# A change to a kernel

A Trainium2 kernel in raw Bass. Each change is traced through the code before it is run; then its result is given, and at the end why.

## The inputs

The reference program's inputs, by name, type and shape:

~~~text
L0_attn_x: float32 [1, 1024, 256]
L0_attn_wq: float32 [256, 2048]
L0_attn_w_down: float32 [256, 128]
L0_attn_w_up: float32 [128, 4096]
L0_attn_wo: float32 [2048, 256]
L0_ffn_router_w: float32 [64, 256]
L0_ffn_w1: float32 [64, 96, 256]
L0_ffn_v1: float32 [64, 96, 256]
L0_ffn_w2: float32 [64, 96, 256]
L0_c: float32 [1, 256]
L0_wmod: float32 [256, 1536]
L1_attn_ln_gamma: float32 [256]
L1_attn_ln_beta: float32 [256]
L1_attn_expand: float32 [1088, 256]
L1_attn_project: float32 [256, 512]
L1_attn_pos_mult: float32 []
L1_ffn_gate_w: float32 [8, 256]
L1_ffn_expert_wg: float32 [8, 352, 256]
L1_ffn_expert_wd: float32 [8, 256, 176]
L1_ffn_shared_wg: float32 [704, 256]
L1_ffn_shared_wd: float32 [256, 352]
L1_c: float32 [1, 256]
L1_wmod: float32 [256, 1536]
~~~

## The kernel

This version passes the check below. Parts that the changes do not touch are left out, as marked.

~~~python
from contextlib import ExitStack
import concourse.bass as bass
from concourse import mybir
F32 = mybir.dt.float32
F32R = mybir.dt.float32r
BF16 = mybir.dt.bfloat16
ALU = mybir.AluOpType
ACT = mybir.ActivationFunctionType
AX = mybir.AxisListType.X
P = 128
T = 1024
NT = T // P
D = 256
KD = D // P
H = 16
DH = 128
LAG = 7
QLAG = 3
# ... lines 19 to 31 left out
def wait_pos(eng, sem, count):
    if not isinstance(count, int) or count > 0:
        eng.wait_ge(sem, count)
def finish_modulation(dve, m, gneg, gsign, step):
    dve.tensor_scalar(m[:, :, 1, :], m[:, :, 1, :], 1.0, None, ALU.add).then_inc(step, 1)
    dve.tensor_scalar(gneg[:], m[:, :, 2, :], -1.0, 0.25, ALU.mult, ALU.max).then_inc(step, 1)
    dve.tensor_scalar(gsign[:], m[:, :, 2, :], 0.0, 2.0, ALU.is_ge, ALU.mult).then_inc(step, 1)
    dve.wait_ge(step, 3)
    dve.tensor_tensor(gneg[:], gneg[:], m[:, :, 2, :], ALU.max).then_inc(step, 1)
    dve.wait_ge(step, 4)
    dve.scalar_tensor_tensor(m[:, :, 2, :], gsign[:], -1.0, gneg[:], ALU.add, ALU.mult).then_inc(step, 1)
def modulation(nc, src, cst, late, modv, s_col, x_res, load_sem, norm_sems, stats, mv):
    with ExitStack() as ctx:
        c_col = ctx.enter_context(nc.sbuf_tensor("c_col", [P, 2, KD], F32))
        s_wide = ctx.enter_context(nc.sbuf_tensor("s_wide", [P, KD, P], F32))
        wmod = ctx.enter_context(nc.sbuf_tensor("wmod", [P, KD, 6 * D], F32))
        gneg = ctx.enter_context(nc.sbuf_tensor("gneg", [P, 2, D], F32))
        gsign = ctx.enter_context(nc.sbuf_tensor("gsign", [P, 2, D], F32))
        ps = [ctx.enter_context(nc.psum_tensor(f"mod_ps{i}", [P, 512], F32)) for i in range(3)]
        c_loaded, wmod_loaded, const_loaded = (nc.alloc_semaphore(n) for n in ("c_loaded", "wmod_loaded", "const_loaded"))
        silu_done, wide_done, mod_ready, mod_copied, gate_step = (
            nc.alloc_semaphore(n) for n in ("silu_done", "wide_done", "mod_ready", "mod_copied", "gate_step"))
        with nc.Block() as block:
            @block.sync
            def _(sp):
# ... lines 57 to 59 left out
                sp.dma_start(wmod[:], src["L0_wmod"].rearrange("(k p) n -> p k n", p=P)).then_inc(wmod_loaded, 16)
                sp.dma_start(x_res[:], src["L0_attn_x"].rearrange("o (n p) d -> p (o n) d", p=P)).then_inc(load_sem, 16)
                for dst, name in cst:
                    sp.dma_start(dst, src[name]).then_inc(const_loaded, 16)
                for dst, name, loaded in late:
                    sp.dma_start(dst, src[name]).then_inc(loaded, 16)
# ... lines 66 to 68 left out
            def _(act):
                act.wait_ge(c_loaded, 32)
                act.activation(s_col[:], c_col[:], ACT.Silu).then_inc(silu_done, 1)
            @block.tensor
            def _(pe):
                pe.wait_ge(wmod_loaded, 16)
                pe.wait_ge(wide_done, KD)
                for n in range(3):
                    for k in range(KD):
                        mm = pe.matmul(ps[n][:], s_wide[:, k, :], wmod[:, k, n * 512:(n + 1) * 512], start=(k == 0), stop=(k == KD - 1))
                    mm.then_inc(mod_ready, 1)
            @block.vector
            def _(dve):
                dve.wait_ge(silu_done, 1)
                for k in range(KD):
                    dve.tensor_copy(s_wide[:, k, :], s_col[:, 0, k:k + 1].to_broadcast([P, P])).then_inc(wide_done, 1)
                dve.wait_ge(load_sem, 16)
                for t in range(NT):
# ... lines 87 to 95 stand in the diff
            nc.alloc_semaphore("ln_" + n) for n in ("stats", "mv", "std", "rstd", "z", "h", "turned", "copied", "copied_k1", "cols"))
        self.norms = self.turns = self.folded = 0
def tile_stats(dve, sems, norm, x_t, stats, mv, t):
    dve.bn_stats(stats[:, t, :], x_t).then_inc(sems.stats, 1)
    dve.wait_ge(sems.stats, norm * NT + t + 1)
    dve.bn_aggr(mv[:, t, :], stats[:, t, :]).then_inc(sems.mv, 1)
def norm_tiles(nc, tag, sems, x, scale, shift, h, mv, eps_col, hT=None, ident=None, loads=None, next_stats=None):
    with ExitStack() as ctx:
# ... lines 104 to 106 left out
        ps = [ctx.enter_context(nc.psum_tensor(f"{tag}_ps{i}", [P, 512], F32)) for i in range(4)]
        norms, turns = sems.norms, sems.turns
        with nc.Block() as block:
# ... lines 110 to 114 left out
            def _(dve):
                for t in range(NT):
                    dve.scalar_tensor_tensor(z[:, t, :], x[:, t, :], mv[:, t, 0:1], scale, ALU.subtract, ALU.mult).then_inc(sems.z, 1)
# ... lines 118 to 121 left out
                for t in range(NT):
                    dve.wait_ge(sems.z, (norms - sems.folded) * NT + t + 1)
                    dve.scalar_tensor_tensor(h[:, t, :], z[:, t, :], rstd[:, t:t + 1], shift, ALU.mult, ALU.add).then_inc(sems.h, 1)
# ... lines 125 to 128 left out
            def _(act):
                act.activation(std[:], mv[:, :, 1], ACT.Sqrt, bias=eps_col[:]).then_inc(sems.std, 1)
# ... lines 131 to 147 left out
def norm_turned(nc, tag, sems, x, scale, shift, hT, mv, ident, eps_col, loads=None):
    with ExitStack() as ctx:
# ... lines 150 to 152 left out
        cols = ctx.enter_context(nc.sbuf_tensor(f"{tag}_cols", [P, 2, KD], F32))
        ps = [[ctx.enter_context(nc.psum_tensor(f"{tag}_ps{k}{i}", [P, 512], F32)) for i in range(2)] for k in range(KD)]
# ... lines 155 to 204 left out
def latent(nc, hT, ckvT, ckv, w_down, ident):
    with ExitStack() as ctx:
        ps = [ctx.enter_context(nc.psum_tensor(f"lat_ps{i}", [P, 512], F32)) for i in range(4)]
        lat_ready, lat_copied, turned, ckv_copied = (nc.alloc_semaphore("lat_" + n) for n in ("ready", "copied", "turned", "ckv_copied"))
        with nc.Block() as block:
            @block.tensor
            def _(pe):
# ... lines 212 to 215 left out
                for c in range(2):
# ... lines 217 to 219 left out
                    mm.then_inc(turned, 1)
            @block.vector
            def _(dve):
                for c in range(2):
                    dve.wait_ge(lat_ready, c + 1)
                    dve.tensor_copy(ckvT[:, c * 512:(c + 1) * 512], ps[c][:]).then_inc(lat_copied, 1)
            @block.scalar
            def _(act):
                for c in range(2):
                    act.wait_ge(turned, c + 1)
                    act.activation(ckv[:, 4 * c:4 * c + 4, :], ps[2 + c][:].rearrange("p (n l) -> p n l", n=4), ACT.Copy).then_inc(ckv_copied, 1)
def attention0(nc, src, hT, ckvT, ckv, outT, wv_t, wo, late_loaded, rope, rope_loaded, ident, ident_b, mask_b):
    with ExitStack() as ctx:
        def sb(name, shape, dt=F32):
# ... lines 234 to 249 stand in the diff
        sems = []
        def sem(n):
# ... lines 252 to 259 stand in the diff
        t_copied = [sem("t_copied0"), sem("t_copied1")]
        pv_done, o_copied, pool_steps = sem("pv_done"), sem("o_copied"), sem("pool_steps")
        wov_ready, wov_copied = sem("wov_ready"), sem("wov_copied")
        wq_d = src["wq_split"].rearrange("(k p) n -> p k n", p=P)
        wk_d = src["w_k"]
        def scores_view(slot, i):
            w = (i + 1) * P
            if w <= 512:
                return s_ps[slot][:, 0:1, 0:w], [(0, 0, w)]
            return s_ps[slot][:, 0:2, 0:w // 2], [(0, 0, w // 2), (1, w // 2, w)]
        def steps(eng, step):
# ... lines 271 to 276 left out
            for i in range(NT):
                step(H - 1, i, (H - 1) % 2)
            for i in range(3):
                step(H, i, H % 2)
        def at(h, i, u):
            if i < 0:
                h, i, u = h - 1, i + NT, 1 - u
            if i >= NT:
                h, i, u = h + 1, i - NT, 1 - u
# ... lines 286 to 298 stand in the diff
                    for b in range(2):
# ... lines 300 to 330 stand in the diff
                        for bank, lo, hi in parts:
                            top = max(hi, 2 * P)
                            for m, (q, k) in enumerate(((qk_hi, qk_hi), (qk_hi, qk_lo), (qk_lo, qk_hi))):
                                mm = pe.matmul(s_ps[i % 2][:, bank, 0:top - lo], q[u][:, 0, i * P:(i + 1) * P], k[u][:, 1, lo:top],
                                               start=(m == 0), stop=(m == 2 and hi < (i + 1) * P), skip_group_check=True)
# ... lines 336 to 341 stand in the diff
                            before = g - 2 if j == 0 else hp * 4 + tp - 4
                            wait_pos(pe, t_copied[j], before)
                            for kb in range(4 * j, min(4 * j + 4, tp + 1)):
                                mm = pe.transpose(t_ps[j][:, (kb % 4) * P:(kb % 4 + 1) * P],
                                                  probs[tp % 4][:, kb * P:(kb + 1) * P], ident[:])
                            mm.then_inc(t_ready[j], 1)
# ... lines 348 to 368 stand in the diff
                        pe.wait_ge(wov_copied, n - 3)
                    for v in range(2):
                        mm = pe.matmul(s_ps[n // 2 % 2][:, n % 2, v * D:(v + 1) * D], wv_t[:, 2 * n + v, :], wo[:, 2 * n + v, :],
                                       start=(v == 0), stop=True, skip_group_check=True)
                    mm.then_inc(wov_ready, 1)
                pe.wait_ge(wov_copied, H // 2)
# ... lines 375 to 393 stand in the diff
                    if real(h1):
                        dve.wait_ge(exp_done, g)
                        dve.reciprocal(rinv[:, t1 % 4:t1 % 4 + 1], rowsum[:, t1 % 4:t1 % 4 + 1]).then_inc(recip_done, 1)
                    if real(h):
                        dve.wait_ge(s_ready, g + 1)
                        dve.tensor_reduce(nmax[:, i % 4:i % 4 + 1], scores_view(i % 2, i)[0], mybir.AxisListType.XY, ALU.max,
                                          negate=True).then_inc(max_done, 1)
                    if real(hp) and tp >= 4:
                        dve.wait_ge(t_ready[1], hp * 4 + tp - 3)
                        wait_pos(dve, pv_done, g - 3)
                        w = tp - 3
                        dve.tensor_copy(probsT[tp % 2][:, 4:4 + w, :], t_ps[1][:, 0:w * P].rearrange("p (a c) -> p a c", a=w))\
                           .then_inc(t_copied[1], 1)
# ... lines 407 to 432 stand in the diff
                        w = min(tp + 1, 4)
                        act.activation(probsT[tp % 2][:, 0:w, :], t_ps[0][:, 0:w * P].rearrange("p (a c) -> p a c", a=w),
                                       ACT.Copy).then_inc(t_copied[0], 1)
                    if real(h):
                        act.wait_ge(max_done, g + 1)
                        view, parts = scores_view(i % 2, i)
# ... lines 439 to 479 stand in the diff
    with ExitStack() as ctx:
        wo_hi, wo_lo = (ctx.enter_context(nc.sbuf_tensor(f"wo_{n}", [P, H, D], F32R)) for n in ("hi", "lo"))
        o_hi, o_lo = ([ctx.enter_context(nc.sbuf_tensor(f"o_{n}{i}", [P, H, P], F32R)) for i in range(2)] for n in ("hi", "lo"))
        part = [ctx.enter_context(nc.sbuf_tensor(f"wo_part{i}", [P, D], F32)) for i in range(2)]
        ps = [ctx.enter_context(nc.psum_tensor(f"wo_ps{i}", [P, 512], F32)) for i in range(2)]
        y_ready, gated, added, hi_done, lo_done = (nc.alloc_semaphore("wo_" + n) for n in ("ready", "gated", "added", "hi_done", "lo_done"))
        def tile(t):
            return outT[:, :, t * P:(t + 1) * P]
        with nc.Block() as block:
# ... lines 489 to 492 left out
            def _(act):
                act.activation(wo_hi[:], wo[:], ACT.Copy).then_inc(hi_done, 1)
                for t in range(1, NT):
                    if t >= 3:
                        act.wait_ge(y_ready, t - 1)
                    act.activation(o_hi[t % 2][:], tile(t), ACT.Copy).then_inc(hi_done, 1)
# ... lines 499 to 533 left out
def route0(nc, loaded, rw, ones_b, before_b, tok_id, wmod, s_col, mod1, hT, h_stored, info, place, posT, ident):
    with ExitStack() as ctx:
        def sb(name, shape, dt=F32):
            return ctx.enter_context(nc.sbuf_tensor(name, shape, dt))
        def sem(n):
            return nc.alloc_semaphore("r0_" + n)
        s_wide = sb("s_wide1", [P, KD, P])
        mod_ps = [ctx.enter_context(nc.psum_tensor(f"mod1_ps{i}", [P, 512], F32)) for i in range(3)]
# ... lines 542 to 547 left out
        ps = [ctx.enter_context(nc.psum_tensor(f"r_ps{i}", [P, 512], F32)) for i in range(4)]
# ... lines 549 to 636 left out
class ExpertLoads0:
    RING = 4
    def __init__(self, nc, ctx, src, ident):
        def sb(name, shape, dt=F32):
            return ctx.enter_context(nc.sbuf_tensor(name, shape, dt))
        self.src, self.ident = src, ident
# ... lines 643 to 645 left out
        self.slot_c, self.own = sb("slot_c", [P, C0]), sb("e_own", [P, 3 * EPB])
        self.w_ready = [nc.alloc_semaphore(f"e0_w_ready{i}") for i in range(self.RING)]
        self.const_ready, self.y_ready = nc.alloc_semaphore("e0_const_ready"), nc.alloc_semaphore("e0_y_ready")
# ... lines 649 to 655 left out
def experts0(nc, src, load, norm_sems, stats, mv, h_rows, place, info, slot_c, own, posT, mod1, gate, x_res):
    with ExitStack() as ctx:
        def sb(name, shape, dt=F32):
            return ctx.enter_context(nc.sbuf_tensor(name, shape, dt))
        def sem(n):
            return nc.alloc_semaphore("e0_" + n)
        w_up, w_dn, sel, c_col = load.w_up, load.w_dn, load.sel, load.c_col
        w_ready, const_ready, y_ready = load.w_ready, load.const_ready, load.y_ready
# ... lines 664 to 675 left out
        gneg, gsign = sb("gneg1", [P, 2, D]), sb("gsign1", [P, 2, D])
# ... lines 677 to 688 left out
        def real(b):
            return 0 <= b < NSB
# ... lines 691 to 693 left out
        with nc.Block() as block:
# ... lines 695 to 699 left out
            def _(pe):
# ... lines 701 to 705 left out
                for b in STEPS:
# ... lines 707 to 741 left out
                    if real(b - 3):
                        pe.wait_ge(lo_done, b - 2)
                        pe.wait_ge(back_done, 2 * b - 4)
                        for t in range(NT):
                            for y in (y_hi, y_lo):
                                mm = pe.matmul(sum_ps[:, t // 2, t % 2, :], back[(b - 3) % 4][:, t * P:(t + 1) * P], y[(b - 3) % 2][:],
                                               start=(b == 3 and t % 2 == 0 and y is y_hi), stop=(b == NSB + 2 and y is y_lo),
                                               skip_group_check=True)
# ... lines 750 to 833 left out
def project1(nc, w_loaded, pos_loaded, w, pm, hT, qT, kT, value, catT, bias, mask_b):
    VAL, PRE = EXP1 - D, EXP1
    with ExitStack() as ctx:
        def sb(name, shape, dt=F32):
            return ctx.enter_context(nc.sbuf_tensor(name, shape, dt))
        def sem(n):
            return nc.alloc_semaphore("p1_" + n)
# ... lines 841 to 843 left out
        ps = [ctx.enter_context(nc.psum_tensor(f"p1_ps{i}", [P, 512], F32)) for i in range(8)]
        h_hi, h_lo = sb("h2_hi", [P, KD, T], F32R), sb("h2_lo", [P, KD, T], F32R)
        w_hi, w_lo = sb("expand_hi", [P, KD, 2 * EXP1], F32R), sb("expand_lo", [P, KD, 2 * EXP1], F32R)
        w_v = w[:, :, 6 * QK1:]
        pos_abs, pos_ln, pos_step = (sem(n) for n in ("pos_abs", "pos_ln", "pos_step"))
        hi_done, lo_done, qk_hi = (sem(n) for n in ("hi_done", "lo_done", "qk_hi"))
        qk_ready, qk_copied, v_ready, v_gate, v_done, l_ready, l_gate, l_done = (
            sem(n) for n in ("qk_ready", "qk_copied", "v_ready", "v_gate", "v_done", "l_ready", "l_gate", "l_done"))
# ... lines 852 to 941 left out
def attend1(nc, src, weights, norm_sems, stats, mv, qT, kT, value, catT, bias, hm, gate, x_res, ident):
    with ExitStack() as ctx:
        def sb(name, shape, dt=F32):
            return ctx.enter_context(nc.sbuf_tensor(name, shape, dt))
        def sem(n):
            return nc.alloc_semaphore("a1_" + n)
        proj = sb("proj1", [P, 4, D])
        s_sb = [sb(f"s1_{i}", [P, T]) for i in range(2)]
        probs = [sb(f"probs1_{i}", [P, T]) for i in range(3)]
        probsT = [sb(f"probs1T{i}", [P, NT, P]) for i in range(2)]
# ... lines 952 to 955 left out
        o_ps = ctx.enter_context(nc.psum_tensor("o1_ps", [P, 512], F32))
        y_ps = ctx.enter_context(nc.psum_tensor("y1_ps", [P, 512], F32))
        w_loaded, s_ready, biased, max_done, exp_done, recip_done, norm_done, pv_done, o_copied, y_ready, y_step, added = (
# ... lines 959 to 962 left out
        parts = [[(0, 0, (i + 1) * P)] if i < 4 else [(0, 0, (i + 1) * P // 2), (1, (i + 1) * P // 2, (i + 1) * P)] for i in range(NT)]
# ... lines 964 to 1068 left out
def route1(nc, loaded, rw, hT, combT_hi, combT_lo, h_hi, h_lo, ident):
    with ExitStack() as ctx:
        def sb(name, shape, dt=F32):
            return ctx.enter_context(nc.sbuf_tensor(name, shape, dt))
# ... lines 1073 to 1078 left out
        ps = ctx.enter_context(nc.psum_tensor("r1_ps", [P, 512], F32))
        turn_ps = [ctx.enter_context(nc.psum_tensor(f"r1_turn_ps{i}", [P, 512], F32)) for i in range(2)]
        logits_ready, shifted_done, exp_done, step_done, split_done, comb_done, comb_turned, comb_hi, comb_lo = (
            nc.alloc_semaphore("r1_" + n) for n in ("logits_ready", "shifted_done", "exp_done", "step_done", "split_done", "comb_done", "comb_turned", "comb_hi", "comb_lo"))
# ... lines 1083 to 1086 left out
        with nc.Block() as block:
# ... lines 1088 to 1115 left out
            def _(dve):
# ... lines 1117 to 1148 left out
                for j in range(2):
                    dve.wait_ge(comb_hi, j + 1)
                    cols = slice(j * 512, (j + 1) * 512)
                    dve.tensor_tensor(combT_lo[0:NE1, cols], turn_ps[j][0:NE1, :], combT_hi[0:NE1, cols], ALU.subtract).then_inc(comb_lo, 1)
class ExpertWeights1:
    def __init__(self, nc, ctx, src):
        def sb(name, shape, dt=F32):
            return [ctx.enter_context(nc.sbuf_tensor(f"{name}{i}", shape, dt)) for i in range(2)]
        self.src = src
# ... lines 1158 to 1160 left out
        self.ready = [nc.alloc_semaphore(f"w1_ready{i}") for i in range(2)]
        self.up_hi, self.up_split, self.dn_split = (nc.alloc_semaphore("w1_" + n) for n in ("up_hi", "up_split", "dn_split"))
    def load(self, sp, c, b):
# ... lines 1164 to 1171 left out
def experts1(nc, weights, h_hi, h_lo, combT_hi, combT_lo, gate, x_res, out):
    with ExitStack() as ctx:
        def sb(name, shape, dt=F32):
            return ctx.enter_context(nc.sbuf_tensor(name, shape, dt))
        def sem(n):
            return nc.alloc_semaphore("e1_" + n)
        UNITS, W = 2, T // 2
        wd, wu_hi, wu_lo, wd_hi, wd_lo = weights.wd, weights.wu_hi, weights.wu_lo, weights.wd_hi, weights.wd_lo
        w_ready, up_split, dn_split = weights.ready, weights.up_split, weights.dn_split
# ... lines 1181 to 1198 left out
        def real(c):
            return not isinstance(c, int) or 0 <= c < NC1
        with nc.Block() as block:
# ... lines 1202 to 1232 left out
            def _(pe):
                def product(out, b, g, toks):
                    for k in range(KD):
                        cols = slice((2 * k + g) * P, (2 * k + g + 1) * P)
# ... lines 1237 to 1239 left out
                def step(c, b):
                    if real(c):
                        pe.wait_ge(up_split, c + 1)
                        for q in range(UNITS):
                            toks = slice(q * W, (q + 1) * W)
                            unit = UNITS * c + q
# ... lines 1246 to 1253 left out
                    if real(c - 1):
                        first, last = isinstance(c, int) and c == 1, isinstance(c, int) and c == NC1
# ... lines 1256 to 1265 left out
            def _(act):
                def step(c, b):
                    if not real(c):
                        return
                    for q in range(UNITS + 1):
# ... lines 1271 to 1275 left out
                        if q >= 1:
                            act.wait_ge(act_done, n)
                            wait_pos(act, dn_done, c - 1)
                            act.activation(a_hi[b][:, (q - 1) * W:q * W], act_w[(q - 1) % 2][:], ACT.Copy).then_inc(hi_done, 1)
                steps(act, step)
            @block.vector
            def _(dve):
                def step(c, b):
                    if not real(c):
                        return
                    for q in range(UNITS + 1):
                        n = UNITS * c + q
                        if q < UNITS:
# ... lines 1289 to 1291 left out
                            dve.tensor_tensor(glu[q % 2][:], sil[q % 2][:], bank(b, q, 1)[:], ALU.mult).then_inc(glu_done, 1)
                        if q >= 1:
                            cols = slice((q - 1) * W, q * W)
                            dve.wait_ge(hi_done, n)
                            dve.tensor_tensor(a_lo[b][:, cols], act_w[(q - 1) % 2][:], a_hi[b][:, cols], ALU.subtract).then_inc(lo_done, 1)
                        if q < UNITS:
# ... lines 1298 to 1300 left out
                            dve.tensor_tensor(act_w[q % 2][:], glu[q % 2][:], bank(b, q, 2)[:], ALU.mult).then_inc(act_done, 1)
                steps(dve, step)
                dve.wait_ge(dn_done, NC1)
                for q in range(NT // 2):
                    dve.tensor_tensor(part[:, q], sum_ps[:, q], gate.unsqueeze(1).to_broadcast([P, 2, D]), ALU.mult).then_inc(gated, 1)
                dve.wait_ge(gated, NT // 2)
                for q in range(2, NT // 2):
                    x = x_res[:, 2 * q:2 * q + 2, :]
                    dve.tensor_tensor(x, x, part[:, q], ALU.add).then_inc(added_late, 1)
def rest(nc, src, norm_sems, stats, mv, x_res, row, modv, s_col, ident, mask_b, eps_col, out, stop):
# ... lines 1311 to 1316 stand in the diff
        h_rows = nc.dram_tensor("h1_rows", (T, D), F32).ap()
        with ExitStack() as routing:
            h = routing.enter_context(nc.sbuf_tensor("h1", [P, NT, D], F32))
            hT = routing.enter_context(nc.sbuf_tensor("h1T", [P, KD, T], F32))
            rw = routing.enter_context(nc.sbuf_tensor("rw", [P, KD, E0], F32))
            ones_b, before_b = (routing.enter_context(nc.sbuf_tensor(n, [P, P], BF16)) for n in ("ones_b", "before_b"))
            tok_id = routing.enter_context(nc.sbuf_tensor("tok_id", [P, NT, 2], BF16))
            wmod = routing.enter_context(nc.sbuf_tensor("wmod1", [P, KD, 6 * D], F32))
            loaded, h_stored = nc.alloc_semaphore("r0_loaded"), nc.alloc_semaphore("r0_h_stored")
            norms = norm_sems.norms
            def loads(sp):
                for dst, name in ((rw, "router_t"), (ones_b, "ones_b"), (before_b, "before_b"), (tok_id, "tok_id"), (wmod, "wmod1_p")):
                    sp.dma_start(dst[:], src[name]).then_inc(loaded, 16)
                load.constants(sp)
                for t in range(NT):
                    sp.wait_ge(norm_sems.h, norms * NT + t + 1)
                    sp.dma_start(h_rows[t * P:(t + 1) * P, :], h[:, t, :]).then_inc(h_stored, 16)
# ... lines 1334 to 1341 stand in the diff
        def sb(name, shape, dt=F32):
            return ctx.enter_context(nc.sbuf_tensor(name, shape, dt))
        weights = ExpertWeights1(nc, ctx, src)
        layer1(nc, src, norm_sems, stats, mv, x_res, row, ident, mask_b, eps_col, weights)
        if stop < 4:
            return
        h_hi, h_lo = sb("h3_hi", [P, KD, T], F32R), sb("h3_lo", [P, KD, T], F32R)
        combT_hi, combT_lo = sb("combT_hi", [P, T], F32R), sb("combT_lo", [P, T], F32R)
        rw = sb("rw1", [P, KD, E1])
        with nc.sbuf_tensor("h3T", [P, KD, T], F32) as hT:
            rw_loaded = nc.alloc_semaphore("r1_loaded")
            norm_turned(nc, "ln4", norm_sems, x_res, row(1, 4), row(1, 3), hT, mv, ident, eps_col,
                        lambda sp: sp.dma_start(rw[:], src["gate_t"]).then_inc(rw_loaded, 16))
            route1(nc, rw_loaded, rw, hT, combT_hi, combT_lo, h_hi, h_lo, ident)
        experts1(nc, weights, h_hi, h_lo, combT_hi, combT_lo, row(1, 5), x_res, out)
def layer1(nc, src, norm_sems, stats, mv, x_res, row, ident, mask_b, eps_col, weights):
    with ExitStack() as ctx:
        def sb(name, shape, dt=F32):
            return ctx.enter_context(nc.sbuf_tensor(name, shape, dt))
        rows = sb("ln_rows", [P, 2, D])
        hm, hT, mv2 = sb("hm", [P, NT, D]), sb("h2T", [P, KD, T]), sb("mv2", [P, NT, 2])
# ... lines 1363 to 1365 left out
        rows_loaded, w_loaded, pos_loaded = (nc.alloc_semaphore("p1_" + n) for n in ("rows_loaded", "w_loaded", "pos_loaded"))
        def load_rows(sp):
            sp.dma_start(rows[:, 0, :], src["ln_gamma"].to_broadcast([P, D])).then_inc(rows_loaded, 16)
            sp.dma_start(rows[:, 1, :], src["ln_beta"].to_broadcast([P, D])).then_inc(rows_loaded, 16)
            sp.dma_start(w[:], src["expand_t"]).then_inc(w_loaded, 16)
            sp.dma_start(pm[:], src["pos_mult"].to_broadcast([P, 1])).then_inc(pos_loaded, 16)
            sp.dma_start(bias[:], src["rel"]).then_inc(pos_loaded, 16)
            sp.wait_ge(rows_loaded, 32)
        norm_tiles(nc, "ln2", norm_sems, x_res, row(1, 1), row(1, 0), hm, mv, eps_col, loads=load_rows, next_stats=(stats, mv2))
        norm_turned(nc, "ln3", norm_sems, hm, rows[:, 0, :], rows[:, 1, :], hT, mv2, ident, eps_col)
        project1(nc, w_loaded, pos_loaded, w, pm, hT, qT, kT, value, catT, bias, mask_b)
        attend1(nc, src, weights, norm_sems, stats, mv, qT, kT, value, catT, bias, hm, row(1, 2), x_res, ident)
def store(nc, x, out):
    with nc.semaphore("stored") as stored, nc.Block() as block:
        @block.sync
        def _(sp):
            sp.dma_start(out.rearrange("o (n p) d -> p (o n) d", p=P), x[:]).then_inc(stored, 16)
            sp.wait_ge(stored, 16)
def build(nc, src, out, stop=99):
    with ExitStack() as ctx:
# ... lines 1386 to 1392 stand in the diff
        s_col = sb("s_col", [P, 2, KD])
        stats, mv = sb("stats", [P, NT, 6]), sb("mv", [P, NT, 2])
# ... lines 1395 to 1408 stand in the diff
                ckv = first.enter_context(nc.sbuf_tensor("ckv", [P, NT, P], F32))
                wv_t = first.enter_context(nc.sbuf_tensor("wv_t", [P, H, P], F32))
                modulation(nc, src, consts + [(w_down[:], "w_down_p")],
                           [(wo[:], "wo_p", late_loaded), (wv_t[:], "wv_t", late_loaded), (rope[:], "rope", rope_loaded)],
                           modv, s_col, x_res, x_loaded, norm_sems, stats, mv)
                norm_turned(nc, "ln0", norm_sems, x_res, row(0, 1), row(0, 0), hT, mv, ident, eps_col)
                latent(nc, hT, ckvT, ckv, w_down, ident)
                done_sems = attention0(nc, src, hT, ckvT, ckv, outT, wv_t, wo, late_loaded, rope, rope_loaded, ident, ident_b, mask_b)
            output0(nc, done_sems, norm_sems, stats, mv, outT, wo, row(0, 2), x_res)
        if stop > 1:
            rest(nc, src, norm_sems, stats, mv, x_res, row, modv, s_col, ident, mask_b, eps_col, out, stop)
        if stop < 4:
            store(nc, x_res, out)
def laid_out(inputs):
    import numpy as np
    a = {k: np.ascontiguousarray(v) for k, v in inputs.items()}
    f32 = np.float32
    wq = a["L0_attn_wq"].reshape(D, H, DH // 2, 2).transpose(0, 1, 3, 2).reshape(D, H * DH)
    wup = a["L0_attn_w_up"].reshape(P, H, 2, DH)
    wk = wup[:, :, 0].reshape(P, H, DH // 2, 2).transpose(0, 1, 3, 2).reshape(P, H * DH)
# ... lines 1429 to 1437 stand in the diff
        "L0_attn_x": a["L0_attn_x"], "wq_split": wq, "w_k": wk, "wv_t": wup[:, :, 1].transpose(2, 1, 0),
        "wo_p": a["L0_attn_wo"].reshape(H, DH, D).transpose(1, 0, 2),
        "w_down_p": a["L0_attn_w_down"].reshape(KD, P, P).transpose(1, 0, 2),
        "L0_c": a["L0_c"], "L1_c": a["L1_c"], "L0_wmod": a["L0_wmod"], "wmod1_p": a["L1_wmod"].reshape(KD, P, 6 * D).transpose(1, 0, 2),
        "rope": table, "ident": np.eye(P, dtype=f32), "ident_b": np.eye(P).astype(bf),
        "mask_b": np.where(upper, -3e38, 0.0).astype(bf), "eps": np.full((P, 1), EPS, f32),
    }
    experts, slots = np.arange(P), np.arange(SLOTS)
    w1 = np.stack([a["L0_ffn_w1"], a["L0_ffn_v1"]]).reshape(2, E0, F0, KD, P)
    out |= {
        "router_t": a["L0_ffn_router_w"].reshape(E0, KD, P).transpose(2, 1, 0),
        "ones_b": np.ones((P, P)).astype(bf), "before_b": upper.astype(bf),
        "slot_c": np.tile(np.arange(C0, dtype=f32), (P, 1)),
# ... lines 1451 to 1475 left out
def kernel(**inputs):
# ... lines 1477 to 1481 left out
    src = {n: nc.dram_tensor(f"in_{n}", a.shape, _mybir.dt.from_np(a.dtype), kind="ExternalInput").ap() for n, a in arrays.items()}
# ... lines 1483 to 1486 left out
~~~

## The check

Each version is built for the chip and then run in the instruction-level simulator with its race detector on. The run must end, and the outputs must be finite and agree with the reference within bounds. A version can fail by a data race, a semaphore race, a deadlock, NaN or inf, wrong values, a read of memory that it has not written, or a refusal by the build. The simulator fills memory that was never written with NaN and refuses most reads of bytes that still belong to an earlier tile.

## Change 1, to the kernel above

~~~diff
--- before.py
+++ after.py
@@ -87,9 +87,9 @@
                     tile_stats(dve, norm_sems, norm_sems.norms, x_res[:, t, :], stats, mv, t)
                 for n in range(3):
                     dve.wait_ge(mod_ready, n + 1)
-                    dve.tensor_copy(modv[:, 0, n * 512:(n + 1) * 512], ps[n][:]).then_inc(mod_copied, 1)
+                    dve.tensor_copy(modv[0][:, n * 512:(n + 1) * 512], ps[n][:]).then_inc(mod_copied, 1)
                 dve.wait_ge(mod_copied, 3)
-                finish_modulation(dve, modv[:, 0].rearrange("p (a b d) -> p a b d", a=2, b=3), gneg, gsign, gate_step)
+                finish_modulation(dve, modv[0][:].rearrange("p (a b d) -> p a b d", a=2, b=3), gneg, gsign, gate_step)
 class NormSems:
     def __init__(self, nc):
         self.stats, self.mv, self.std, self.rstd, self.z, self.h, self.turned, self.copied, self.copied_k1, self.cols = (
@@ -234,16 +234,18 @@
             return ctx.enter_context(nc.sbuf_tensor(name, shape, dt))
         def ps(name):
             return ctx.enter_context(nc.psum_tensor(name, [P, 512], F32))
-        w_q = [sb(f"w_q{b}", [P, KD, DH]) for b in range(2)]
-        w_k = [sb(f"w_k{b}", [P, DH]) for b in range(2)]
+        w_qk = [sb(f"w_qk{b}", [P, KD + 1, DH]) for b in range(2)]
+        w_hi = [sb(f"w_hi{b}", [P, KD + 1, DH], F32R) for b in range(2)]
+        w_lo = [sb(f"w_lo{b}", [P, KD + 1, DH], F32R) for b in range(2)]
+        hT_hi, hT_lo = sb("hT_hi", [P, KD, T], F32R), sb("hT_lo", [P, KD, T], F32R)
+        ckvT_hi, ckvT_lo = sb("ckvT_hi", [P, T], F32R), sb("ckvT_lo", [P, T], F32R)
         qk_hi = [sb(f"qk_hi{b}", [P, 2, T], F32R) for b in range(2)]
         qk_lo = [sb(f"qk_lo{b}", [P, 2, T], F32R) for b in range(2)]
-        rope_a = [sb(f"rope_a{b}", [P, 2, DH]) for b in range(2)]
-        rope_b = [sb(f"rope_b{b}", [P, 2, DH]) for b in range(2)]
-        rope_r = [sb(f"rope_r{b}", [P, 2, DH]) for b in range(4)]
-        turned = [sb(f"turned{b}", [P, 2, P]) for b in range(2)]
-        probs = [sb(f"probs{b}", [P, T]) for b in range(4)]
-        probsT = [sb(f"probsT{b}", [P, NT, P]) for b in range(2)]
+        probs = [sb(f"probs{b}", [P, (5 + b) * P]) for b in range(4)]
+        rope_a = [hT[:, 0, b * 512:(b + 1) * 512] for b in range(2)]
+        rope_b = [hT[:, 1, b * 512:(b + 1) * 512] for b in range(2)]
+        rope_r = [ckvT[:, b * 512:(b + 1) * 512] for b in range(2)]
+        probsT = [wv_t[:, b * NT:(b + 1) * NT, :] for b in range(2)]
         nmax, rowsum, rinv = sb("nmax", [P, 4]), sb("rowsum", [P, 4]), sb("rinv", [P, 4])
         s_ps = [ctx.enter_context(nc.psum_tensor(f"s_ps{b}", [P, 2, 512], F32)) for b in range(2)]
         t_ps, o_ps, pj_ps = [ps("t_ps0"), ps("t_ps1")], ps("o_ps"), ps("pj_ps")
@@ -252,8 +254,9 @@
             sems.append(nc.alloc_semaphore("a0_" + n))
             return sems[-1]
         w_ready = [sem("w_ready0"), sem("w_ready1")]
-        proj_done, ab_done, rope_done, qk_turned, qk_copied, qk_split = (
-            sem(n) for n in ("proj_done", "ab_done", "rope_done", "qk_turned", "qk_copied", "qk_split"))
+        x_hi, x_lo, x_lo1, w_hi_done, w_split = (sem(n) for n in ("x_hi", "x_lo", "x_lo1", "w_hi_done", "w_split"))
+        proj_done, ab_done, rope_done, qk_hi_done, qk_split = (
+            sem(n) for n in ("proj_done", "ab_done", "rope_done", "qk_hi_done", "qk_split"))
         s_ready, max_done, exp_done, recip_done, norm_done = (
             sem(n) for n in ("s_ready", "max_done", "exp_done", "recip_done", "norm_done"))
         t_ready = [sem("t_ready0"), sem("t_ready1")]
@@ -286,13 +289,21 @@
             return h, i, u, h * NT + i
         def real(h):
             return not isinstance(h, int) or 0 <= h < H
+        def unit(h, i, u):
+            if i < 0:
+                h, i, u = h - 1, i + NT, 1 - u
+            return h + 1, 1 - u, i // 2, 4 * (h + 1) + i // 2
+        def coming(h):
+            return not isinstance(h, int) or 1 <= h < H
+        def half(j):
+            return slice(j // 2 * 512, (j // 2 + 1) * 512)
         with nc.Block() as block:
             @block.sync
             def _(sp):
                 def load(h, b):
-                    wait_pos(sp, proj_done, NT * (h - 1))
-                    sp.dma_start(w_q[b][:], wq_d[:, :, bass.ds(h * DH, DH)]).then_inc(w_ready[b], 16)
-                    sp.dma_start(w_k[b][:], wk_d[:, bass.ds(h * DH, DH)]).then_inc(w_ready[b], 16)
+                    wait_pos(sp, w_split, h - 1)
+                    sp.dma_start(w_qk[b][:, 0:KD, :], wq_d[:, :, bass.ds(h * DH, DH)]).then_inc(w_ready[b], 16)
+                    sp.dma_start(w_qk[b][:, KD, :], wk_d[:, bass.ds(h * DH, DH)]).then_inc(w_ready[b], 16)
                 load(0, 0)
                 load(1, 1)
                 with sp.Fori(1, H // 2) as pair:
@@ -300,31 +311,25 @@
                         load(2 * pair + b, b)
             @block.tensor
             def _(pe):
-                def project(h, i, u, n):
+                def project(h, u, j, n):
                     wait_pos(pe, ab_done, n)
-                    pe.wait_ge(w_ready[u], 16 * h + 32 - 16 * u)
-                    for k in range(KD):
-                        pe.matmul(pj_ps[:, 0:DH], hT[:, k, i * P:(i + 1) * P], w_q[u][:, k, :],
-                                  start=(k == 0), stop=(k == KD - 1))
-                    pe.matmul(pj_ps[:, DH:2 * DH], ckvT[:, i * P:(i + 1) * P], w_k[u][:],
-                              start=False, stop=True, skip_group_check=True).then_inc(proj_done, 1)
-                def turn_qk(n, b, g):
-                    pe.wait_ge(rope_done, n + 1)
-                    wait_pos(pe, o_copied, g - 3)
-                    wait_pos(pe, qk_copied, n)
-                    for j in range(2):
-                        mm = pe.transpose(o_ps[:, (2 + j) * P:(3 + j) * P], rope_r[b][:, j, :], ident[:])
-                    mm.then_inc(qk_turned, 1)
+                    if j == 0:
+                        pe.wait_ge(w_split, h + 1)
+                    parts = [(k, hT_hi[:, k, half(j)], hT_lo[:, k, half(j)]) for k in range(KD)]
+                    if j % 2:
+                        parts = [(KD, ckvT_hi[:, half(j)], ckvT_lo[:, half(j)])]
+                    for m, (k, x_h, x_l) in enumerate(parts):
+                        pe.matmul(pj_ps[:], w_hi[u][:, k, :], x_h, start=(m == 0), stop=False)
+                        pe.matmul(pj_ps[:], w_lo[u][:, k, :], x_h, start=False, stop=False)
+                        mm = pe.matmul(pj_ps[:], w_hi[u][:, k, :], x_l, start=False, stop=(m == len(parts) - 1))
+                    mm.then_inc(proj_done, 1)
                 def step(h, i, u):
                     g = h * NT + i
-                    hn, tn, un, n = at(h, i + LAG, u)
                     hp, tp, up, _ = at(h, i - 2, u)
                     hv, tv, _, _ = at(h, i - 3, u)
-                    hl = at(h, i + LAG - QLAG, u)[0]
-                    if real(hl):
-                        turn_qk(n - QLAG, (i + LAG - QLAG) % 4, g)
                     if real(h):
-                        pe.wait_ge(qk_split, g + (2 if i == 0 else 1))
+                        if i % 4 == 0:
+                            pe.wait_ge(qk_split, 4 * h + 2 + i // 2)
                         wait_pos(pe, exp_done, g - 1)
                         _, parts = scores_view(i % 2, i)
                         d0 = i * P
@@ -336,6 +341,10 @@
                         mm = pe.matmul(s_ps[i % 2][:, bank, d0 - lo:d0 - lo + P], ident_b[:], mask_b[:],
                                        start=False, stop=True, skip_group_check=True)
                         mm.then_inc(s_ready, 1)
+                    if i % 2:
+                        hn, un, j, n = unit(h, i, u)
+                        if coming(hn):
+                            project(hn, un, j, n)
                     if real(hp):
                         pe.wait_ge(norm_done, g - 1)
                         for j in range(tp // 4 + 1):
@@ -348,21 +357,23 @@
                     if real(hv):
                         pe.wait_ge(t_copied[0], g - 2)
                         wait_pos(pe, o_copied, g - 3)
-                        if real(hl):
-                            pe.wait_ge(qk_copied, n - QLAG + 1)
                         for kb in range(tv + 1):
                             if kb == 4:
                                 pe.wait_ge(t_copied[1], hv * 4 + tv - 3)
                             mm = pe.matmul(o_ps[:, 0:P], ckv[:, kb, :], probsT[tv % 2][:, kb, :],
                                            start=(kb == 0), stop=(kb == tv))
                         mm.then_inc(pv_done, 1)
-                    if real(hn):
-                        project(hn, tn, un, n)
                 for n in range(H // 2):
-                    if QLAG <= n < LAG:
-                        turn_qk(n - QLAG, (n - QLAG) % 4, 0)
-                    if n < LAG:
-                        project(0, n, 0, n)
+                    if 3 <= n < 7:
+                        if n == 3:
+                            pe.wait_ge(x_lo, 1)
+                        if n == 4:
+                            pe.wait_ge(x_lo, 2)
+                        if n == 5:
+                            pe.wait_ge(x_lo1, 1)
+                        if n == 6:
+                            pe.wait_ge(x_lo, 3)
+                        project(0, 0, n - 3, n - 3)
                     if n == 0:
                         pe.wait_ge(late_loaded, 32)
                     if n >= 4:
@@ -375,19 +386,19 @@
                 steps(pe, step)
             @block.vector
             def _(dve):
-                def rope_products(i, n, b):
+                def rope_first(j, n):
                     dve.wait_ge(proj_done, n + 1)
                     wait_pos(dve, rope_done, n - 1)
-                    x = pj_ps[:, 0:2 * DH].rearrange("p (a d) -> p a d", a=2)
-                    half, cos, sin = DH // 2, rope[:, 0, i], rope[:, 1, i]
-                    dve.tensor_tensor(rope_a[b][:].rearrange("p a (s d) -> p a s d", s=2), x.rearrange("p a (s d) -> p a s d", s=2),
-                                      cos.unsqueeze(2).to_broadcast([P, 2, 2, half]), ALU.mult)
-                    dve.scalar_tensor_tensor(rope_b[b][:, :, 0:half], x[:, :, half:DH], -1.0, sin, ALU.mult, ALU.mult)
-                    dve.tensor_tensor(rope_b[b][:, :, half:DH], x[:, :, 0:half], sin, ALU.mult).then_inc(ab_done, 1)
+                    dve.tensor_tensor(rope_a[j % 2], pj_ps[:], rope[:, 0, half(j)], ALU.mult)
+                    dve.tensor_tensor(rope_b[j % 2][0:P // 2], pj_ps[P // 2:P, :], rope[P // 2:P, 1, half(j)], ALU.mult)
+                def rope_second(j):
+                    dve.tensor_tensor(rope_b[j % 2][P // 2:P], pj_ps[0:P // 2, :], rope[0:P // 2, 1, half(j)], ALU.mult).then_inc(ab_done, 1)
+                def split_weights(h, u):
+                    dve.wait_ge(w_hi_done, h + 1)
+                    dve.scalar_tensor_tensor(w_lo[u][:, 0:KD, :], w_qk[u][:, 0:KD, :], DH ** -0.5, w_hi[u][:, 0:KD, :], ALU.mult, ALU.subtract)
+                    dve.tensor_tensor(w_lo[u][:, KD, :], w_qk[u][:, KD, :], w_hi[u][:, KD, :], ALU.subtract).then_inc(w_split, 1)
                 def step(h, i, u):
                     g = h * NT + i
-                    hn, tn, un, n = at(h, i + LAG, u)
-                    hl, tl, ul, nl = at(h, i + LAG - QLAG, u)
                     h1, t1, _, _ = at(h, i - 1, u)
                     hp, tp, up, _ = at(h, i - 2, u)
                     ho, to, _, _ = at(h, i - 3, u)
@@ -407,26 +418,47 @@
                     if real(ho):
                         dve.wait_ge(pv_done, g - 2)
                         dve.tensor_copy(outT[:, ho, to * P:(to + 1) * P], o_ps[:, 0:P]).then_inc(o_copied, 1)
-                    if real(hn):
-                        rope_products(tn, n, (i + LAG) % 2)
+                    if i % 2 == 0:
+                        hn, un, j, n = unit(h, i - 1, u)
+                        if coming(hn):
+                            rope_second(j)
+                    if i == 0 and coming(h + 1):
+                        split_weights(h + 1, 1 - u)
+                    if i % 2 == 1:
+                        hn, un, j, n = unit(h, i, u)
+                        if coming(hn):
+                            rope_first(j, n)
+                dve.wait_ge(x_hi, 1)
+                dve.tensor_tensor(hT_lo[:, :, half(0)], hT[:, :, half(0)], hT_hi[:, :, half(0)], ALU.subtract).then_inc(x_lo, 1)
+                split_weights(0, 0)
+                for c in range(2):
+                    dve.wait_ge(x_hi, 2 + 2 * c)
+                    dve.tensor_tensor(ckvT_lo[:, half(2 * c)], ckvT[:, half(2 * c)], ckvT_hi[:, half(2 * c)], ALU.subtract).then_inc(x_lo, 1)
+                dve.wait_ge(x_lo1, 1)
                 dve.wait_ge(rope_loaded, 16)
-                for n in range(LAG):
-                    rope_products(n, n, n % 2)
+                for j in range(4):
+                    rope_first(j, j)
+                    rope_second(j)
                 steps(dve, step)
             @block.scalar
             def _(act):
-                def copy_qk(i, u, n):
-                    act.wait_ge(qk_turned, n + 1)
-                    wait_pos(act, qk_split, n - 1)
-                    x = o_ps[:, 2 * P:4 * P].rearrange("p (a c) -> p a c", a=2)
-                    act.activation(qk_hi[u][:, :, i * P:(i + 1) * P], x, ACT.Copy)
-                    act.activation(turned[i % 2][:], x, ACT.Copy).then_inc(qk_copied, 1)
+                def high_qk(u, j, n):
+                    act.wait_ge(rope_done, n + 1)
+                    act.activation(qk_hi[u][:, j % 2, half(j)], rope_r[j % 2], ACT.Copy).then_inc(qk_hi_done, 1)
+                def high_weights(h, u):
+                    act.wait_ge(w_ready[u], 16 * h + 32 - 16 * u)
+                    wait_pos(act, proj_done, 4 * (h - 1))
+                    act.activation(w_hi[u][:, 0:KD, :], w_qk[u][:, 0:KD, :], ACT.Copy, scale=DH ** -0.5)
+                    act.activation(w_hi[u][:, KD, :], w_qk[u][:, KD, :], ACT.Copy).then_inc(w_hi_done, 1)
                 def step(h, i, u):
                     g = h * NT + i
-                    hl, tl, ul, nl = at(h, i + LAG - QLAG, u)
                     hp, tp, up, _ = at(h, i - 2, u)
-                    if real(hl):
-                        copy_qk(tl, ul, nl)
+                    if i % 2:
+                        hn, un, j, n = unit(h, i - 2, u)
+                        if coming(hn):
+                            high_qk(un, j, n)
+                    if i == 0 and coming(h + 1):
+                        high_weights(h + 1, 1 - u)
                     if real(hp):
                         act.wait_ge(t_ready[0], g - 1)
                         wait_pos(act, pv_done, g - 3)
@@ -439,41 +471,44 @@
                         out = probs[i % 4][:, 0:(i + 1) * P].rearrange("p (a c) -> p a c", a=len(parts))
                         act.activation(out, view, ACT.Exp, bias=nmax[:, i % 4:i % 4 + 1],
                                        accum_out=rowsum[:, i % 4:i % 4 + 1]).then_inc(exp_done, 1)
+                act.activation(hT_hi[:, :, half(0)], hT[:, :, half(0)], ACT.Copy).then_inc(x_hi, 1)
+                high_weights(0, 0)
+                act.activation(ckvT_hi[:, half(0)], ckvT[:, half(0)], ACT.Copy).then_inc(x_hi, 1)
+                act.activation(hT_hi[:, :, half(2)], hT[:, :, half(2)], ACT.Copy).then_inc(x_hi, 1)
+                act.activation(ckvT_hi[:, half(2)], ckvT[:, half(2)], ACT.Copy).then_inc(x_hi, 1)
                 for n in range(H // 2):
-                    if QLAG <= n < LAG:
-                        copy_qk(n - QLAG, 0, n - QLAG)
+                    if n >= 4:
+                        high_qk(0, n - 4, n - 4)
                     act.wait_ge(wov_ready, n + 1)
                     act.activation(wo[:, 2 * n:2 * n + 2, :], s_ps[n // 2 % 2][:, n % 2, :].rearrange("p (v d) -> p v d", v=2),
                                    ACT.Copy).then_inc(wov_copied, 1)
                 steps(act, step)
             @block.gpsimd
             def _(pool):
-                def rope_sum(n, b, r):
+                def rope_sum(j, n):
                     pool.wait_ge(ab_done, n + 1)
-                    wait_pos(pool, qk_turned, n - 3)
-                    pool.tensor_tensor(rope_r[r][:], rope_a[b][:], rope_b[b][:], ALU.add).then_inc(rope_done, 1)
-                def split_qk(i, u, n):
-                    pool.wait_ge(qk_copied, n + 1)
-                    cols = slice(i * P, (i + 1) * P)
-                    pool.tensor_tensor(qk_lo[u][:, :, cols], turned[i % 2][:], qk_hi[u][:, :, cols], ALU.subtract).then_inc(qk_split, 1)
+                    pool.tensor_tensor(rope_r[j % 2], rope_a[j % 2], rope_b[j % 2], ALU.add).then_inc(rope_done, 1)
+                def split_qk(u, j, n):
+                    pool.wait_ge(qk_hi_done, n + 1)
+                    pool.tensor_tensor(qk_lo[u][:, j % 2, half(j)], rope_r[j % 2], qk_hi[u][:, j % 2, half(j)], ALU.subtract).then_inc(qk_split, 1)
                 def step(h, i, u):
                     g = h * NT + i
-                    hn, _, _, n = at(h, i + LAG, u)
-                    hl, tl, ul, nl = at(h, i + LAG - QLAG, u)
                     h1, t1, _, _ = at(h, i - 1, u)
                     if real(h1):
                         pool.wait_ge(recip_done, g)
                         pool.sem_inc(pool_steps, 1)
                         p = probs[t1 % 4][:, 0:(t1 + 1) * P]
                         pool.tensor_scalar(p, p, rinv[:, t1 % 4:t1 % 4 + 1], 1.0, ALU.mult, ALU.mult).then_inc(norm_done, 1)
-                    if real(hl):
-                        split_qk(tl, ul, nl)
-                    if real(hn):
-                        rope_sum(n, (i + LAG) % 2, (i + LAG) % 4)
-                for n in range(LAG):
-                    if n >= QLAG:
-                        split_qk(n - QLAG, 0, n - QLAG)
-                    rope_sum(n, n % 2, n % 4)
+                    hn, un, j, n = unit(h, i - 2 if i % 2 else i - 1, u)
+                    if coming(hn) and i % 2:
+                        split_qk(un, j, n)
+                    elif coming(hn):
+                        rope_sum(j, n)
+                pool.wait_ge(x_hi, 3)
+                pool.tensor_tensor(hT_lo[:, :, half(2)], hT[:, :, half(2)], hT_hi[:, :, half(2)], ALU.subtract).then_inc(x_lo1, 1)
+                for j in range(4):
+                    rope_sum(j, j)
+                    split_qk(0, j, j)
                 steps(pool, step)
     return sems
 def output0(nc, done_sems, norm_sems, stats, mv, outT, wo, gate, x_res):
@@ -1311,6 +1346,7 @@
     with ExitStack() as ctx:
         def sb(name, shape, dt=F32):
             return ctx.enter_context(nc.sbuf_tensor(name, shape, dt))
+        modv.append(sb("modv1", [P, 6 * D]))
         posT = sb("posT", [P, T], BF16)
         place, info = sb("place", [P, NT, E0]), sb("info", [P, NT, NSB, INFO], BF16)
         load = ExpertLoads0(nc, ctx, src, ident)
@@ -1334,8 +1370,8 @@
                 for b in range(load.RING):
                     load(sp, b, b)
             norm_tiles(nc, "ln1", norm_sems, x_res, row(0, 4), row(0, 3), h, mv, eps_col, hT, ident, loads)
-            route0(nc, loaded, rw, ones_b, before_b, tok_id, wmod, s_col, modv[:, 1], hT, h_stored, info, place, posT, ident)
-        experts0(nc, src, load, norm_sems, stats, mv, h_rows, place, info, load.slot_c, load.own, posT, modv[:, 1], row(0, 5), x_res)
+            route0(nc, loaded, rw, ones_b, before_b, tok_id, wmod, s_col, modv[1][:], hT, h_stored, info, place, posT, ident)
+        experts0(nc, src, load, norm_sems, stats, mv, h_rows, place, info, load.slot_c, load.own, posT, modv[1][:], row(0, 5), x_res)
     if stop < 3:
         return
     with ExitStack() as ctx:
@@ -1386,7 +1422,7 @@
         def sb(name, shape, dt=F32):
             return ctx.enter_context(nc.sbuf_tensor(name, shape, dt))
         x_res = sb("x_res", [P, NT, D])
-        modv = sb("modv", [P, 2, 6 * D])
+        modv = [sb("modv0", [P, 6 * D])]
         ident, ident_b = sb("ident", [P, P]), sb("ident_b", [P, P], BF16)
         mask_b = sb("mask_b", [P, P], BF16)
         eps_col = sb("eps_col", [P, 1])
@@ -1395,14 +1431,14 @@
         x_loaded = nc.alloc_semaphore("x_loaded")
         norm_sems = NormSems(nc)
         def row(l, j):
-            return modv[:, l, j * D:(j + 1) * D]
+            return modv[l][:, j * D:(j + 1) * D]
         consts = [(ident[:], "ident"), (ident_b[:], "ident_b"), (mask_b[:], "mask_b"), (eps_col[:], "eps")]
         with ExitStack() as inner:
             outT = inner.enter_context(nc.sbuf_tensor("outT", [P, H, T], F32))
             wo = inner.enter_context(nc.sbuf_tensor("wo", [P, H, D], F32))
             late_loaded, rope_loaded = nc.alloc_semaphore("late_loaded"), nc.alloc_semaphore("rope_loaded")
             with ExitStack() as first:
-                rope = first.enter_context(nc.sbuf_tensor("rope", [P, 2, NT, 2, DH // 2], F32))
+                rope = first.enter_context(nc.sbuf_tensor("rope", [P, 2, T], F32))
                 w_down = first.enter_context(nc.sbuf_tensor("w_down", [P, KD, P], F32))
                 hT = first.enter_context(nc.sbuf_tensor("hT", [P, KD, T], F32))
                 ckvT = first.enter_context(nc.sbuf_tensor("ckvT", [P, T], F32))
@@ -1429,9 +1465,7 @@
     inv_freq = (1.0 / 10000.0 ** (np.arange(0, DH, 2, dtype=f32) / f32(DH))).astype(f32)
     ang = np.arange(T, dtype=f32)[:, None] * inv_freq[None, :]
     cos, sin = np.cos(ang).astype(f32), np.sin(ang).astype(f32)
-    table = np.stack([cos, sin])
-    table = np.stack([table * f32(DH ** -0.5), table], axis=2)
-    table = table.reshape(2, NT, P, 2, DH // 2).transpose(2, 0, 1, 3, 4)
+    table = np.stack([np.concatenate([cos.T, cos.T]), np.concatenate([sin.T, -sin.T])], axis=1)
     upper = np.arange(P)[None, :] > np.arange(P)[:, None]
     bf = np.dtype("bfloat16")
     out = {
~~~

### Trace

1. The diff, hunk by hunk.
 - modulation: `modv[:, 0, ...]` becomes `modv[0][...]`, now a list of tensors.
 - attention0 buffers: w_qk, w_hi, w_lo, hT_hi/lo and ckvT_hi/lo are new. probs shrink to `(5 + b) * P`. rope_a/rope_b alias hT, rope_r aliases ckvT, probsT aliases wv_t.
 - Semaphores: x_hi, x_lo, x_lo1, w_hi_done, w_split and qk_hi_done are new; qk_turned and qk_copied go.
 - sync: load waits on w_split.
 - tensor: project makes a 512-column transposed product in pj_ps; turn_qk goes.
 - vector: rope_first, rope_second and split_weights. scalar: high_qk and high_weights. gpsimd: rope_sum and split_qk per half.
 - rest: `modv.append(sb("modv1", [P, 6 * D]))`; route0 and experts0 take `modv[1][:]`.
 - build: modv is `[sb("modv0", ...)]`, row indexes the list, rope is [P, 2, T]. laid_out: new table.

2. Space in attention0, per partition. Outer: x_res 8192, modv0 6144, ident 512, ident_b and mask_b 512, eps, s_col, stats and mv 276, together 15636. outT 65536 and wo 16384 give 97556. rope 8192, w_down 1024, hT 8192, ckvT 4096, ckv 4096, wv_t 8192 give 131348. Local: weights 9216, hT halves 16384, ckvT halves 8192, qk 32768, probs 13312, small 48, giving 211268. The Trainium skill's SBUF page leaves about 208 KiB, 212992 bytes. It fits with about 1,500 to spare.

3. Does a probs buffer get too short? Tile i uses `probs[i % 4]` with (i+1)*P columns. The largest i for b is 4+b, needing (5+b)*P. Exact fit.

4. Aliasing in the preamble. hT readers: ACT writes hT_hi half(0) (x_hi 1) and half(2) (x_hi 3); DVE subtracts half(0) (x_lo 1); pool subtracts half(2) (x_lo1 1). DVE waits `x_lo1, 1` before any rope_first, and pool's read there followed x_hi 3. rope_first(0) also waits proj_done 1, which PE gives after x_lo 1. ckvT: ACT reads at x_hi 2 and 4, DVE waits for 2 and 4, and pool's first rope_sum waits ab_done 1, issued after both DVE reads. PE waits x_lo 1, 2, x_lo1 1, x_lo 3 for j = 0..3, matching the halves read. Closed.

5. Does the preamble hang? PE at n=3 projects unit 0 and needs x_lo 1 and w_split 1. ACT gives x_hi 1, then w_hi_done 1 once w_ready[0] is 32; DVE gives both. ACT at n=4 waits rope_done 1, supplied from PE's n=3. PE at n=4 projects unit 1 (ab_done 1) before waiting wov_copied 1, which ACT gave at n=0. ACT n=5, 6, 7 need units 1, 2, 3 from PE n=4, 5, 6. PE at n=6 needs wov_copied 3 only after its projection. No cycle.

6. Middle trip, head h. At i=1 PE projects unit n=4(h+1), waiting ab_done n and w_split h+2. split_weights(h+1) at DVE i=0 brings that count after w_hi_done h+2. ACT high_weights(h+1) waits proj_done 4h, so head h-1's readers of the same w_hi are finished (their units end at count 4h). load(h+1) waits w_split h, which frees the w_qk of head h-1. w_ready: h=0 32, h=1 32, h=2 64, all full counts.
 DVE runs rope_first at i=1 and rope_second at i=2; pool sums at i=2; ACT rounds at i=3 through `unit(h, i - 2, u)`; pool splits at i=3. Unit 3 is projected at i=7, summed at (h+1, 0) and split at (h+1, 1). PE waits qk_split 4h+2 at i=0 and 4h+4 at i=4; tiles 0..3 read columns below 512 only. Good.

7. Reuse. rope_first(n) waits rope_done n-1, so sum n-2 has consumed rope_a[n%2] and rope_b[n%2]. rope_r is rewritten by pool after split n-2, which followed ACT's read via qk_hi_done. pj_ps is rewritten after ab_done n. qk_hi of the other parity is written after a proj_done that PE issued behind head h-1's last scores; the PE page says matmuls complete in program order. probsT over wv_t: the writers wait t_ready, incremented by transposes behind all wv_t matmuls.

8. Ends. At h=0, i=0 `unit(0, -1, 0)` returns hn=0, and `coming(0)` is False. Head 15, i=0 sums hn=15, unit 63, and i=1 splits it. Step (16, 0) gives hn=16, not coming. The `steps` prologue is left out, but its visible tail peels H-1 and then runs three steps of H, which is what is needed.

9. Operands. `rope_b[...][0:P // 2]` takes pj_ps and rope both from partition 64 and writes from partition 0. One input is PSUM and one SBUF, so there is no pair of SBUF tensor inputs in different quadrants. Pool touches only SBUF. The output of 512 fp32 is one bank. Table: rows 0-63 hold sin and rows 64-127 hold -sin, so low = x_hi * (-sin) and high = x_lo * sin, right for the rotation. The query scale moved into w_hi and w_lo, for k < KD only.

10. modv. modv[0] lives in build's outer stack. Where does modv[1] live? The append stands under the first `with ExitStack() as ctx:` of rest, beside posT and load. route0 and experts0 run inside it, so they are covered. Then comes `if stop < 3: return` and a second `with ExitStack() as ctx:`. The first stack has closed, so modv1's 6144 bytes are released. Before the change modv was [P, 2, 6*D] in build and outlived all of this.

11. Who reads modv[1] afterwards? layer1: `row(1, 1), row(1, 0)` in ln2 and `row(1, 2)` as the gate of attend1; rest: `row(1, 4), row(1, 3)` in ln4 and `row(1, 5)` in experts1. All go through `modv[l][:, ...]` to the released bytes. Nothing copies them first.

12. Who takes the bytes? modv1 was the first allocation of the released stack. The second stack's first allocation is `weights = ExpertWeights1(nc, ctx, src)`, ahead of everything in layer1. With stack allocation its staging or split buffers cover modv1's place. Their exact order and size are left out (1158-1160). attend1 receives `weights`, and `load(self, sp, c, b)` is a sync DMA, so the first expert weights appear to be fetched while attend1 runs. Its DVE reads `gate` = row(1, 2), bytes 2048 to 3071 of modv1, for each output tile. Nothing printed orders a weight load after those reads, since the author took the two for separate memory.

13. Could it survive? ln2 may still find the old rows, as the weights may not yet be written. By experts1, `part[:, q] = sum_ps * gate` reads row(1, 5) after expert weights have been loaded and split, so values would be wrong even without the race.

14. Weighing. The attention rewrite holds in counts, aliases and space. The certain fault is modv1's lifetime: its readers outlast its stack. What is met first should be the race detector seeing a weight write against the gate reads in attend1. Wrong values come next, and a refused read of another tensor's bytes is possible. The forecast is a data race.

Verdict before the run: it fails with a data race (chance of passing: 5 in 100).

### Result

The version read memory that it had not written, or went out of bounds.

~~~text
RuntimeError: Attempt to read data for sbuf tensor modv1 (id: 61) accessed memory that's potentially conflicting with
  - wu0 (line 1191, 
~~~

## Trying a fix

Steps 10 to 12 found it: the unwritten or foreign bytes refused are those of `modv1`, freed with the first stack of `rest`; `wu0` likely belongs to `ExpertWeights1`. The id 61 is modv1's, line 1191 wu0's. The append belongs in `build`'s outer stack, before `rest`.

~~~diff
--- before.py
+++ after.py
@@ -1347,5 +1347,4 @@
         def sb(name, shape, dt=F32):
             return ctx.enter_context(nc.sbuf_tensor(name, shape, dt))
-        modv.append(sb("modv1", [P, 6 * D]))
         posT = sb("posT", [P, T], BF16)
         place, info = sb("place", [P, NT, E0]), sb("info", [P, NT, NSB, INFO], BF16)
@@ -1453,4 +1452,5 @@
             output0(nc, done_sems, norm_sems, stats, mv, outT, wo, row(0, 2), x_res)
         if stop > 1:
+            modv.append(sb("modv1", [P, 6 * D]))
             rest(nc, src, norm_sems, stats, mv, x_res, row, modv, s_col, ident, mask_b, eps_col, out, stop)
         if stop < 4:
~~~

The tensor now outlives every `row(1, ...)` reader. It is allocated after `inner` closes, so attention0 keeps its spare bytes, about 1,500. In `rest`, modv0 and modv1 together take 12288 bytes, exactly what the old modv held there, so later space totals return to the passing version's. No count changes. The remaining risk is a fault in the attention rewrite that the refused read hid; its traced waits and aliases hold, so a pass is likely. Chance of passing: 86 in 100.

The patched version passed the check.

The pass confirms that `modv1` on `build`'s outer stack ends the refusal and that no other fault shows in the check; the patched version was not run on a chip. It cures the fault and adds no wait. The whole attention rewrite stays. Given up are the 6144 bytes of `modv1` after the first stack of `rest` closes. An outer stack in `rest` around both inner ones would serve too, but no run tried it.

## Why change 1 failed

Once the stack that allocated a tensor has closed, its bytes may go to a later tensor, and a read through the old handle may then be refused. The message names such a pair, `modv1` and `wu0`. Line 1191 of the changed version is the `return` line of `sb` in `ExpertWeights1`, by the numbering of the left-out lines and the shift of 35 in the diff, so `wu0` is one of the buffers of `weights`. Before the change both layers' rows were one tensor on `build`'s outer stack, so `row(1, ...)` stayed valid to the end.

On a chip, likely harm too (not run): `experts1` takes `row(1, 5)` as its gate after expert weights have been loaded, so bytes of the `weights` buffers may have replaced gate values.

The trace in hindsight. Steps 10 to 12 hold. The error is in the forecast of steps 13 and 14. Step 13 says "ln2 may still find the old rows", but for the later reads it names only wrong values and not the check's refusal. Step 14 put the refused read last, as "possible", and a race in `attend1` first. The check's own text says the simulator "refuses most reads of bytes that still belong to an earlier tile". `norm_tiles(nc, "ln2", ..., row(1, 1), row(1, 0), ...)` comes before `attend1`, and the message speaks of a conflict of memory. Which instruction was refused is not shown.

That the bytes of `row(1, 2)` are written by a weight load during `attend1` was assumed for the forecast of a race, since the lines that would show it are left out.

Step 14's judgement that the attention rewrite holds agrees with the pass of the patched version, which keeps that rewrite.

To carry over. When a tensor moves to a narrower allocation scope while a list or closure still hands it out, find its last reader and compare it with the scope's end. If a later allocation may already have been written on those bytes when such a read comes, forecast the ownership refusal at that read, beside a race or wrong value.
